# A change to a kernel

A Trainium2 kernel in Tile for eight cores. Each change is traced through the code before it is run; then its result is given, and at the end why.

## The inputs

From the reference program:

~~~python
kernel_name = 'mk_flamingo_gated_d1_seqx_r8_c419df'
~~~

The reference program's inputs, by name, type and shape, before any split over the cores:

~~~text
x: bfloat16 [8, 256, 128]
ctx_1024: bfloat16 [8, 512, 128]
g_xattn: bfloat16 [1]
g_ffn: bfloat16 [1]
L0_xattn_ln_gamma: bfloat16 [128]
L0_xattn_ln_beta: bfloat16 [128]
L0_xattn_w_q: bfloat16 [128, 1024]
L0_xattn_w_kv: bfloat16 [128, 2048]
L0_xattn_w_out: bfloat16 [1024, 128]
L0_xattn_b_out: bfloat16 [128]
L0_xattn_gate: bfloat16 [1]
L0_ffn_gate_w: bfloat16 [128, 8]
L0_ffn_w1: bfloat16 [8, 128, 512]
L0_ffn_w2: bfloat16 [8, 512, 128]
~~~

## The kernel

This version passes the check below.

~~~python
import math
from concourse import bass, mybir
from concourse.libnrt import PhysicalAddress, get_dma_mask_from_physical, logical_to_physical_core_id
_AX = ("core_a", "core_b", "hbm")
F32 = mybir.dt.float32
BF = mybir.dt.bfloat16
I32 = mybir.dt.int32
ACT = mybir.ActivationFunctionType
ALU = mybir.AluOpType
ENG = mybir.EngineType
X = mybir.AxisListType.X
def input_shard_spec():
    return {"x": (_AX, None, None), "ctx_1024": (_AX, None, None)}
def kernel(tc, ins, outs):
    nc = tc.nc
    out = outs[0]
    V, S, G, T = nc.vector, nc.scalar, nc.gpsimd, nc.tensor
    NP = 8
    CAP = 160.0
    EPS = 1e-5
    with (
        tc.manual_schedule(engines={ENG.PE, ENG.Activation, ENG.DVE}),
        tc.sbuf_pool(name="const", bufs=1) as cp,
        tc.sbuf_pool(name="work", bufs=3) as wp,
        tc.psum_pool(name="ps_j", bufs=3) as psj,
    ):
        S.preload_act_table_set("natural_log_exp_and_others")
        x_sb = cp.tile([128, 2, 128], BF, name="x_sb")
        ctx_sb = cp.tile([128, 4, 128], BF, name="ctx_sb")
        wqa = cp.tile([128, 256], BF, name="wqa")
        wqb = cp.tile([128, 768], BF, name="wqb")
        wka = cp.tile([128, 256], BF, name="wka")
        wkb = cp.tile([128, 768], BF, name="wkb")
        wv = cp.tile([128, 1024], BF, name="wv")
        wo = cp.tile([128, 8, 128], BF, name="wo")
        w1 = cp.tile([128, 8, 512], BF, name="w1")
        w2 = cp.tile([128, 8, 4, 128], BF, name="w2")
        gw = cp.tile([128, 8], BF, name="gw")
        gb = cp.tile([128, 2], BF, name="gb")
        brow = cp.tile([1, 128], BF, name="brow")
        bcol = cp.tile([128, 1], BF, name="bcol")
        gta = cp.tile([128, 2], BF, name="gta")
        gtf = cp.tile([128, 1], BF, name="gtf")
        nc.sync.dma_start(out=x_sb[:], in_=ins["x"][0].rearrange("(p q) d -> p q d", q=2))
        nc.scalar.dma_start(out=ctx_sb[:], in_=ins["ctx_1024"][0].rearrange("(p k) d -> p k d", k=4))
        nc.sync.dma_start(out=wka[:], in_=ins["L0_xattn_w_kv"][:, 0:256])
        nc.scalar.dma_start(out=gb[:, 0:1], in_=ins["L0_xattn_ln_gamma"][:].unsqueeze(1))
        nc.sync.dma_start(out=gb[:, 1:2], in_=ins["L0_xattn_ln_beta"][:].unsqueeze(1))
        nc.sync.dma_start(out=wqa[:], in_=ins["L0_xattn_w_q"][:, 0:256])
        nc.sync.dma_start(out=wv[:], in_=ins["L0_xattn_w_kv"][:, 1024:2048])
        nc.sync.dma_start(out=wkb[:], in_=ins["L0_xattn_w_kv"][:, 256:1024])
        nc.sync.dma_start(out=wqb[:], in_=ins["L0_xattn_w_q"][:, 256:1024])
        nc.sync.dma_start(out=wo[:], in_=ins["L0_xattn_w_out"].rearrange("(c p) d -> p c d", p=128))
        nc.sync.dma_start(out=bcol[:], in_=ins["L0_xattn_b_out"][:].unsqueeze(1))
        nc.sync.dma_start(out=w1[:], in_=ins["L0_ffn_w1"].rearrange("e d f -> d e f"))
        nc.sync.dma_start(out=w2[:], in_=ins["L0_ffn_w2"].rearrange("e (p c) d -> p e c d", c=4))
        ident = cp.tile([128, 128], BF, name="ident")
        tri = cp.tile([128, 128], BF, name="tri")
        ones = cp.tile([128, 256], BF, name="ones")
        onef = cp.tile([128, 1], F32, name="onef")
        gg = cp.tile([128, 18], BF, name="gg")
        warm = cp.tile([128, 512], BF, name="warm")
        wgt = cp.tile([128, 2, 8], F32, name="wgt")
        eps1 = cp.tile([128, 1], F32, name="eps1")
        eps2 = cp.tile([128, 1], F32, name="eps2")
        every = cp.tile([128, 8, 256], BF, name="every")
        allc = cp.tile([1, 8, 8], BF, name="allc")
        rmask = cp.tile([1, 8, 128], BF, name="rmask")
        vaug = cp.tile([128, 4, 16, 66], BF, name="vaug")
        V.memset(ones[:], 1.0)
        V.memset(warm[:], 0.0)
        V.memset(eps1[:], EPS)
        V.memset(eps2[:], EPS * EPS)
        V.memset(onef[:], 1.0)
        V.memset(vaug[:, :, :, 64:65], 1.0)
        V.memset(gg[:, 8:9], 1.0 / 128)
        V.memset(gg[:, 17:18], 0.0)
        G.dma_start(out=gta[:, 0:1], in_=ins["g_xattn"][:].partition_broadcast(128))
        G.dma_start(out=gta[:, 1:2], in_=ins["L0_xattn_gate"][:].partition_broadcast(128))
        G.affine_select(out=ident[:], in_=ones[:, 0:128], compare_op=ALU.is_equal, fill=0.0, base=0, pattern=[[-1, 128]], channel_multiplier=1)
        G.dma_start(out=brow[:], in_=ins["L0_xattn_b_out"][:].unsqueeze(0))
        G.dma_start(out=gw[:], in_=ins["L0_ffn_gate_w"][:, :])
        G.dma_start(out=gtf[:], in_=ins["g_ffn"][:].partition_broadcast(128))
        pid = nc.partition_id()
        tabd = nc.inline_tensor(_rank_table(), name="rank_table")
        G.dma_start(out=rmask[:], in_=tabd[bass.ds(pid, 1), :].rearrange("a (r e) -> a r e", e=128))
        def warmup(n, cols=512):
            d = psj.tile([128, 512], F32, name="wu", tag="pj")
            for i in range(n):
                T.matmul(d[:, 0:cols], ones[:, 0:128], warm[:, 0:cols], start=True, stop=True)
        warmup(5)
        ctxT = cp.tile([128, 512], BF, name="ctxT")
        tp = psj.tile([128, 4, 128], BF, name="tp", tag="pj")
        for k in range(4):
            T.transpose(tp[:, k, :], ctx_sb[:, k, :], ident[:])
        st = cp.tile([128, 2, 6], F32, name="st")
        mv = cp.tile([128, 2, 2], F32, name="mv")
        r1 = cp.tile([128, 2], F32, name="r1")
        xh = cp.tile([128, 2, 128], BF, name="xh")
        xc = cp.tile([128, 2, 128], BF, name="xc")
        for q in range(2):
            V.bn_stats(st[:, q, :], x_sb[:, q, :])
        for q in range(2):
            V.bn_aggr(mv[:, q, :], st[:, q, :])
        S.activation(r1[:], mv[:, :, 1], ACT.Ln, bias=eps2[:], scale=1.0 + EPS)
        S.activation(r1[:], r1[:], ACT.Exp, scale=-0.5)
        S.copy(ctxT[:], tp[:].rearrange("p a b -> p (a b)"))
        gbf = cp.tile([128, 2], F32, name="gbf")
        for q in range(2):
            V.tensor_scalar(xh[:, q, :], x_sb[:, q, :], mv[:, q, 0:1], r1[:, q:q + 1], op0=ALU.subtract, op1=ALU.mult)
        V.tensor_copy(gbf[:], gb[:])
        for q in range(2):
            G.tensor_scalar(xc[:, q, :], x_sb[:, q, :], mv[:, q, 0:1], None, op0=ALU.subtract)
        tga = cp.tile([128, 2], F32, name="tga")
        tgf = cp.tile([128, 1], F32, name="tgf")
        gx = cp.tile([128, 1], F32, name="gx")
        def tanh(dst, src):
            S.activation(dst[:], src[:], ACT.Exp, scale=2.0)
            S.activation(dst[:], dst[:], ACT.Ln, bias=onef[:])
            S.activation(dst[:], dst[:], ACT.Exp, scale=-1.0)
            G.tensor_scalar(dst[:], dst[:], -2.0, 1.0, op0=ALU.mult, op1=ALU.add)
        tanh(tga, gta)
        G.tensor_tensor(gx[:], tga[:, 0:1], tga[:, 1:2], op=ALU.mult)
        for q in range(2):
            ks = slice(q * 64, q * 64 + 64)
            G.affine_select(out=tri[ks].rearrange("p (a b) -> p a b", a=2), in_=ones[ks, 0:128].rearrange("p (a b) -> p a b", a=2), compare_op=ALU.is_ge, fill=0.0, base=-q, pattern=[[1, 2], [2, 64]], channel_multiplier=-2)
        G.iota(wgt[:], pattern=[[0, 2], [-1, 8]], base=8, channel_multiplier=0, allow_small_or_imprecise_dtypes=True)
        G.memset(allc[:], 0.0)
        wsa = cp.tile([128, 8, 64], F32, name="wsa")
        wsb = cp.tile([128, 8, 32], F32, name="wsb")
        woc = cp.tile([128, 8, 128], BF, name="woc")
        G.tensor_tensor(wsa[:], wo[:, :, 0:64], wo[:, :, 64:128], op=ALU.add)
        a, b, n = wsa, wsb, 32
        while n >= 1:
            G.tensor_tensor(b[:, :, 0:n], a[:, :, 0:n], a[:, :, n:2 * n], op=ALU.add)
            a, b, n = b, a, n // 2
        G.tensor_scalar(a[:, :, 0:1], a[:, :, 0:1], 1.0 / 128, None, op0=ALU.mult)
        G.tensor_tensor(woc[:], wo[:], a[:, :, 0:1].to_broadcast([128, 8, 128]), op=ALU.subtract)
        G.memset(every[:], 0.0)
        xT = cp.tile([128, 256], BF, name="xT")
        qT = cp.tile([128, NP, 256], BF, name="qT")
        kT = cp.tile([128, NP, 512], BF, name="kT")
        recall = cp.tile([128, NP, 2, 2, 1], F32, name="recall")
        aTall = cp.tile([128, NP, 2, 128], BF, name="aTall")
        x2 = cp.tile([128, 2, 128], F32, name="x2")
        xcT = cp.tile([128, 256], BF, name="xcT")
        xr = cp.tile([128, 256], BF, name="xr")
        bh = cp.tile([1, 18], BF, name="bh")
        bc = cp.tile([1, 128], BF, name="bc")
        woT = cp.tile([128, 8, 128], BF, name="woT")
        wgg = cp.tile([128, 8, 18], BF, name="wgg")
        pts, pvs, ats = {}, {}, {}
        def proj_k(p, ev=None):
            a = psj.tile([128, 512], F32, name="kq", tag="pj")
            w = wka[:, p * 128:(p + 1) * 128] if p < 2 else wkb[:, (p - 2) * 128:(p - 1) * 128]
            T.matmul(a[:], w, ctxT[:], start=True, stop=True)
            (ev or V.tensor_copy)(kT[:, p, :], a[:])
        def proj_q(p, n=2, ev=None):
            b = psj.tile([128, n, 256], F32, name="qq", tag="pj")
            for i in range(n):
                r = p + i
                w = wqa[:, r * 128:(r + 1) * 128] if r < 2 else wqb[:, (r - 2) * 128:(r - 1) * 128]
                T.matmul(b[:, i], w, xT[:], start=True, stop=True)
            (ev or V.tensor_copy)(qT[:, p:p + n, :], b[:])
        def proj_v(j, kk):
            a = psj.tile([128, 2, 4, 64], F32, name="vv", tag="pj")
            for i in range(2):
                k = kk * 2 + i
                T.matmul(a[:, i], ctxT[:, k * 128:(k + 1) * 128], wv[:, j * 256:j * 256 + 256], start=True, stop=True)
            V.tensor_scalar(vaug[:, kk * 2:kk * 2 + 2, j * 4:j * 4 + 4, 0:64], a[:], gx[:], None, op0=ALU.mult)
        with (
            tc.psum_pool(name="ps_s", bufs=2) as pss,
            tc.psum_pool(name="ps_o", bufs=1) as pso,
        ):
            opT = pso.tile([128, 256], F32, name="opT", tag="op")
            def smm(p, kh):
                sc = pss.tile([128, 2, 2, 256], F32, name="sc", tag="sc")
                for i in range(2):
                    kc = kh * 2 + i
                    for h in range(2):
                        T.matmul(sc[:, h, i, :], kT[h * 64:h * 64 + 64, p, kc * 128:(kc + 1) * 128], qT[h * 64:h * 64 + 64, p, :], start=True, stop=True)
                pts[p, kh] = sc
            def sexp(p, kh):
                pt = wp.tile([128, 2, 2, 256], BF, name="pt", tag="pt", bufs=5)
                S.activation(pt[:], pts[p, kh][:], ACT.Exp, scale=0.125)
                pts[p, kh] = pt
            def pvmm(p, kh):
                if kh == 0:
                    pvs[p] = psj.tile([128, 2, 2, 65], F32, name="pv", tag="pj")
                pv, pt = pvs[p], pts[p, kh]
                for i in range(2):
                    kc = kh * 2 + i
                    for h in range(2):
                        for q in range(2):
                            first = kh == 0 and i == 0 and h == 0 and q == 0
                            T.matmul(pv[:, q, h, :], pt[:, h, i, q * 128:(q + 1) * 128], vaug[:, kc, 2 * p + h, 0:65], start=first, stop=(kc == 3), skip_group_check=True)
            def norm(p):
                pv = pvs[p]
                V.reciprocal(recall[:, p], pv[:, :, :, 64:65])
                at = wp.tile([128, 2, 2, 64], BF, name="at", tag="at")
                V.tensor_tensor(at[:], pv[:, :, :, 0:64], recall[:, p].to_broadcast([128, 2, 2, 64]), op=ALU.mult)
                ats[p] = at
            def outp(p, copy=True):
                at = ats[p]
                ta = psj.tile([128, 2, 128], BF, name="ta", tag="pj")
                for q in range(2):
                    T.transpose(ta[:, q, :], at[:, q, :, :].rearrange("p h d -> p (h d)"), ident[:])
                if copy:
                    V.tensor_copy(aTall[:, p], ta[:])
                ats[p] = ta
            def outT(p):
                if p == 0:
                    T.matmul(opT[:], bc[:], ones[0:1, :], start=True, stop=False, skip_group_check=True)
                    for q in range(2):
                        T.matmul(opT[:].rearrange("p (h q j) -> p q h j", h=2, q=2)[:, q], xc[:, q, :], ident[:].rearrange("p (h j) -> p h j", h=2), start=False, stop=False, skip_group_check=True)
                T.matmul(opT[:], woc[:, p, :], aTall[:, p].rearrange("p a b -> p (a b)"), start=False, stop=(p == NP - 1), skip_group_check=True)
            def logits(lg, p):
                for q in range(2):
                    if p < 0:
                        T.matmul(lg[:, q, :], ones[0:1, 0:128], bh[:], start=(q == 0), stop=False, skip_group_check=True)
                        T.matmul(lg[:, q, :], xr[:, q * 128:(q + 1) * 128], gg[:], start=False, stop=False, skip_group_check=True)
                    else:
                        T.matmul(lg[:, q, :], aTall[:, p, q, :], wgg[:, p, :], start=False, stop=(p == NP - 1), skip_group_check=True)
            warmup(1)
            tx = psj.tile([128, 2, 128], BF, name="tx", tag="pj")
            for q in range(2):
                T.transpose(tx[:, q, :], xh[:, q, :], ident[:])
            V.tensor_scalar(xT[:].rearrange("p (h q j) -> p q h j", h=2, q=2), tx[:].rearrange("p q (h j) -> p q h j", h=2), gbf[:, 0:1], gbf[:, 1:2], op0=ALU.mult, op1=ALU.add)
            proj_k(0, S.copy)
            txr = pss.tile([128, 2, 128], BF, name="txr", tag="sc")
            for q in range(2):
                T.transpose(txr[:, q, :], x_sb[:, q, :], ident[:])
            S.copy(xr[:].rearrange("p (h q j) -> p q h j", h=2, q=2), txr[:].rearrange("p q (h j) -> p q h j", h=2))
            proj_q(0, 1)
            proj_k(1, None)
            smm(0, 0)
            sexp(0, 0)
            proj_v(0, 0)
            proj_q(1, 1)
            smm(0, 1)
            sexp(0, 1)
            proj_v(0, 1)
            proj_k(2)
            bf = cp.tile([1, 128], F32, name="bf")
            bg = cp.tile([1, 9], F32, name="bg")
            def small():
                bs = cp.tile([1, 1], F32, name="bs")
                V.tensor_scalar(bf[:], brow[:], gx[0:1, :], 0.0, op0=ALU.mult, op1=ALU.add, accum_out=bs[:])
                G.tensor_scalar(bs[:], bs[:], 1.0 / 128, None, op0=ALU.mult)
                G.tensor_scalar(bc[:], bf[:], bs[:], None, op0=ALU.subtract)
            def small2():
                gf = cp.tile([128, 8], F32, name="gf")
                gm = psj.tile([128, 8], F32, name="gm", tag="pj")
                T.matmul(gm[:], ones[:, 0:128], gw[:], start=True, stop=True)
                V.scalar_tensor_tensor(gf[:], gm[:], -1.0 / 128, gw[:], op0=ALU.mult, op1=ALU.add)
                G.tensor_copy(gg[:, 0:8], gf[:])
                G.tensor_tensor(gg[:, 9:17], gf[:], gg[:, 0:8], op=ALU.subtract)
            def small3():
                gm = psj.tile([1, 9], F32, name="gm", tag="pj")
                T.matmul(gm[:], bcol[:], gg[:, 0:9], start=True, stop=False)
                T.matmul(gm[:], bcol[:], gg[:, 9:18], start=False, stop=True)
                V.tensor_scalar(bg[:], gm[:], gx[0:1, :], None, op0=ALU.mult)
                G.tensor_copy(bh[:, 0:9], bg[:])
                G.tensor_tensor(bh[:, 9:18], bg[:], bh[:, 0:9], op=ALU.subtract)
            def wot(i):
                tw = psj.tile([128, 4, 128], BF, name="tw", tag="pj")
                for c in range(4):
                    T.transpose(tw[:, c, :], wo[:, i * 4 + c, :], ident[:])
                S.copy(woT[:, i * 4:i * 4 + 4, :], tw[:])
            def wog():
                wp_ = psj.tile([128, 8, 18], F32, name="wp_", tag="pj")
                for c in range(8):
                    T.matmul(wp_[:, c, :], woT[:, c, :], gg[:], start=(c == 0), stop=True, skip_group_check=True)
                wf = cp.tile([128, 8, 9], F32, name="wf")
                V.tensor_reduce(wf[:], wp_[:].rearrange("p c (h e) -> p c e h", h=2), axis=X, op=ALU.add)
                G.tensor_copy(wgg[:, :, 0:9], wf[:])
                G.tensor_tensor(wgg[:, :, 9:18], wf[:], wgg[:, :, 0:9], op=ALU.subtract)
            before = {p: [lambda p=p: proj_k(p + 2)] for p in range(1, 6)}
            after = {
                0: [small, lambda: proj_v(1, 0), lambda: proj_q(3, 1, S.copy)],
                1: [lambda: proj_v(1, 1), lambda: proj_q(4, 2, S.copy)],
                2: [small2, lambda: proj_v(2, 0)],
                3: [lambda: proj_v(2, 1), lambda: proj_q(6, 2, S.copy)],
                4: [lambda: proj_v(3, 0), lambda: wot(0)],
                5: [lambda: proj_v(3, 1), lambda: wot(1), small3],
                6: [wog, lambda: tanh(tgf, gtf)],
            }
            for p in range(NP - 1):
                smm(p + 1, 0)
                sexp(p + 1, 0)
                smm(p + 1, 1)
                if p == 0:
                    proj_q(2, 1, S.copy)
                sexp(p + 1, 1)
                if p > 0:
                    outp(p - 1)
                for f in before.get(p, []):
                    f()
                pvmm(p, 0)
                pvmm(p, 1)
                norm(p)
                for f in after.get(p, []):
                    f()
            p = NP - 1
            pvmm(p, 0)
            outp(p - 1)
            pvmm(p, 1)
            lg = psj.tile([128, 2, 18], F32, name="lg", tag="pj")
            wz = psj.tile([128, 512], F32, name="wz", tag="pj")
            def fill(n, cols):
                for i in range(n):
                    T.matmul(wz[:, 0:cols], ones[:, 0:128], warm[:, 0:cols], start=True, stop=True)
            g1 = cp.tile([128, NP * 4], F32, name="g1")
            g2 = cp.tile([128, NP * 4], F32, name="g2")
            good = cp.tile([128, 1], F32, name="good")
            ngood = cp.tile([1, 1], I32, name="ngood")
            rcf = recall[:].rearrange("p a b c d -> p (a b c d)")
            pv = pvs[p]
            V.reciprocal(recall[:, p], pv[:, :, :, 64:65])
            tas, tz = [], []
            for q in range(2):
                at = wp.tile([128, 2, 64], BF, name="at", tag="at")
                V.tensor_tensor(at[:], pv[:, q, :, 0:64], recall[:, p, q].to_broadcast([128, 2, 64]), op=ALU.mult)
                tas.append(at)
                if q == 0:
                    V.tensor_scalar(g1[:], rcf, 1e-30, None, op0=ALU.is_ge)
            V.scalar_tensor_tensor(g2[:], rcf, 1e30, g1[:], op0=ALU.is_le, op1=ALU.mult, accum_out=good[:])
            for i in range(0, 5):
                outT(i)
            for q in range(2):
                ta = pss.tile([128, 128], BF, name="ta", tag="sc")
                T.transpose(ta[:], tas[q][:].rearrange("p h d -> p (h d)"), ident[:])
                tz.append(ta)
                outT(5 + q)
            gp = psj.tile([1, 1], F32, name="gp", tag="pj")
            T.matmul(gp[:], good[:], onef[:], start=True, stop=True)
            for q in range(2):
                V.tensor_copy(aTall[:, p, q], tz[q][:])
            S.copy(ngood[:], gp[:])
            for i in range(-1, 3):
                logits(lg, i)
            outT(p)
            S.copy(xcT[:], opT[:])
            for i in range(3, NP):
                logits(lg, i)
            fill(1, 128)
            flag = nc.values_load(ngood[:], min_val=0, max_val=128 * NP * 4, skip_runtime_bounds_check_because="the value is only compared, never used as an address")
            with tc.If(flag < 128 * NP * 4):
                _exact_attention(tc, nc, cp, pss, psj, NP, qT, kT, vaug, ident, aTall)
                logits(lg, -1)
                for p in range(NP):
                    outT(p)
                    logits(lg, p)
                S.copy(xcT[:], opT[:])
        with (
            tc.psum_pool(name="ps_h", bufs=3) as psh,
            tc.psum_pool(name="ps_y", bufs=2) as psy,
        ):
            st2 = cp.tile([128, 2, 6], F32, name="st2")
            mv2 = cp.tile([128, 2, 2], F32, name="mv2")
            r2 = cp.tile([128, 2], F32, name="r2")
            lv = cp.tile([128, 2], F32, name="lv")
            lgs = cp.tile([128, 2, 9], F32, name="lgs")
            mx = cp.tile([128, 2, 1], F32, name="mx")
            ls = cp.tile([128, 2, 8], F32, name="ls")
            eq = cp.tile([128, 2, 8], F32, name="eq")
            m2 = cp.tile([128, 2, 1], F32, name="m2")
            oh = cp.tile([128, 2, 8], BF, name="oh")
            ohf = cp.tile([128, 2, 8], F32, name="ohf")
            ohw = cp.tile([128, 2, 8], F32, name="ohw")
            cnt = cp.tile([1, 8], BF, name="cnt")
            pe = cp.tile([128, 2, 8], F32, name="pe")
            pr = cp.tile([128, 2], F32, name="pr")
            rt = cp.tile([128, 2], F32, name="rt")
            rs = cp.tile([128, 2], F32, name="rs")
            lw = cp.tile([128, 2], F32, name="lw")
            ps_ = cp.tile([128, 2, 8], F32, name="ps_")
            pos = cp.tile([128, 2, 1], F32, name="pos")
            wt = cp.tile([128, 2], F32, name="wt")
            yacc = cp.tile([128, 2, 128], F32, name="yacc")
            y = cp.tile([128, 2, 128], BF, name="y")
            NS = 16
            hbs, yps, yts = {}, {}, {}
            def ffn1(s, dve=False):
                q, e = divmod(s, 8)
                h = psh.tile([128, 4, 128], F32, name="h", tag="h")
                for c in range(4):
                    T.matmul(h[:, c, :], w1[:, e, c::4], xcT[:, q * 128:(q + 1) * 128], start=True, stop=True)
                hb = wp.tile([128, 4, 128], BF, name="hb", tag="hb", bufs=6)
                if dve:
                    V.tensor_scalar_max(hb[:], h[:], 0.0)
                else:
                    S.activation(hb[:], h[:], ACT.Relu)
                hbs[s] = hb
            def ffn2(s):
                e = s % 8
                if s < 8 and s % 4 == 0:
                    yt = psy.tile([128, 4, 128], F32, name="yp", tag="yp")
                    for i in range(4):
                        yps[s + i] = yt[:, i, :]
                    yts[s // 4] = yt
                elif s in (8, 9, 12, 14):
                    yps[s] = psj.tile([128, 128], F32, name="yj", tag="pj")[:]
                elif s >= 8:
                    yps[s] = psy.tile([128, 128], F32, name="yp", tag="yp")[:]
                for c in range(4):
                    T.matmul(yps[s], hbs[s][:, c, :], w2[:, e, c, :], start=(c == 0 and (s >= 8 or s % 4 == 0)), stop=(c == 3), skip_group_check=True)
            def comb4(t):
                z = wp.tile([128, 4, 128], F32, name="z", tag="z", bufs=2)
                V.tensor_tensor(z[:], yts[t][:], ohf[:, 0, t * 4:t * 4 + 4].unsqueeze(2).to_broadcast([128, 4, 128]), op=ALU.mult)
                G.tensor_tensor(z[:, 0:2], z[:, 0:2], z[:, 2:4], op=ALU.add)
                if t == 0:
                    G.tensor_tensor(yacc[:, 0, :], z[:, 0], z[:, 1], op=ALU.add)
                else:
                    G.tensor_tensor(z[:, 0], z[:, 0], z[:, 1], op=ALU.add)
                    G.tensor_tensor(yacc[:, 0, :], z[:, 0], yacc[:, 0, :], op=ALU.add)
            def comb(s):
                e = s - 8
                dst = y[:, 1, :] if s == NS - 1 else yacc[:, 1, :]
                src = x2[:, 1, :] if s == 8 else yacc[:, 1, :]
                V.scalar_tensor_tensor(dst, yps[s], ohw[:, 1, e:e + 1], src, op0=ALU.mult, op1=ALU.add)
            ffn1(0)
            tx2 = psj.tile([128, 2, 128], BF, name="tx2", tag="pj")
            for q in range(2):
                T.transpose(tx2[:, q, :], xcT[:, q * 128:(q + 1) * 128], ident[:])
            V.tensor_reduce(lgs[:], lg[:].rearrange("p q (h e) -> p q e h", h=2), axis=X, op=ALU.add)
            V.reduce_max(mx[:], lgs[:, :, 0:8], axis=X)
            V.tensor_tensor(ls[:], lgs[:, :, 0:8], mx[:].to_broadcast([128, 2, 8]), op=ALU.subtract)
            V.scalar_tensor_tensor(eq[:], ls[:], 0.0, wgt[:], op0=ALU.is_ge, op1=ALU.mult)
            V.bn_stats(st2[:, 0, :], tx2[:, 0, :])
            V.reduce_max(m2[:], eq[:], axis=X)
            V.bn_stats(st2[:, 1, :], tx2[:, 1, :])
            V.tensor_tensor(oh[:], wgt[:], m2[:].to_broadcast([128, 2, 8]), op=ALU.is_equal)
            V.bn_aggr(mv2[:, 0, :], st2[:, 0, :])
            V.tensor_tensor(ohf[:], wgt[:], m2[:].to_broadcast([128, 2, 8]), op=ALU.is_equal)
            V.bn_aggr(mv2[:, 1, :], st2[:, 1, :])
            ffn1(1)
            ffn1(2)
            ffn2(0)
            cn = psj.tile([128, 8], F32, name="cn", tag="pj")
            for q in range(2):
                T.matmul(cn[:], ones[:, 0:128], oh[:, q, :], start=(q == 0), stop=(q == 1))
            V.tensor_copy(cnt[:], cn[0:1, :])
            for q in range(2):
                V.tensor_scalar(x2[:, q, :], tx2[:, q, :], lgs[:, q, 8:9], None, op0=ALU.add)
            with tc.collective(replica_groups=[list(range(8))], shared_outs=[allc[:]], sems=1) as cc:
                inc = cc.remote_dma_broadcast_einops(allc[:], cnt[:], remote_sem=cc.sems[0], repeat="R p c -> S p R c")
                cc.wait_inc(cc.sems[0], inc, acquire=[allc[:]])
            ffn1(3)
            ffn2(1)
            ffn1(4)
            ffn2(2)
            S.activation(lv[:], mv2[:, :, 1], ACT.Ln, bias=eps1[:])
            S.activation(r2[:], lv[:], ACT.Exp, scale=-0.5)
            G.tensor_scalar(rt[:], r2[:], tgf[:], None, op0=ALU.mult)
            ffn1(5, True)
            cu = psj.tile([128, 2, 8], F32, name="cu", tag="pj")
            for q in range(2):
                T.matmul(cu[:, q, :], tri[:], oh[:, q, :], start=(q == 0), stop=False, skip_group_check=True)
            T.matmul(cu[:, 1, :], ones[:, 0:128], oh[:, 0, :], start=False, stop=False, skip_group_check=True)
            for q in range(2):
                S.activation(pe[:, q, :], ls[:, q, :], ACT.Exp, scale=r2[:, q:q + 1], accum_out=pr[:, q:q + 1])
            ffn2(3)
            comb4(0)
            V.reciprocal(rs[:], pr[:])
            V.tensor_tensor(lw[:], rs[:], rt[:], op=ALU.mult)
            for s in range(6, NS):
                ffn1(s)
                ffn2(s - 2)
                if s == 6:
                    for r in range(8):
                        T.matmul(cu[:], rmask[:, r, :], allc[:, r, :].unsqueeze(1).to_broadcast([1, 2, 8]), start=False, stop=(r == 7), skip_group_check=True)
                    V.tensor_mul(ps_[:], cu[:], ohf[:])
                    V.reduce_sum(pos[:], ps_[:], axis=X)
                    V.scalar_tensor_tensor(wt[:], pos[:, :, 0], CAP, lw[:], op0=ALU.is_le, op1=ALU.mult)
                    V.tensor_tensor(ohw[:], ohf[:], wt[:].unsqueeze(2).to_broadcast([128, 2, 8]), op=ALU.mult)
                if s == 9:
                    comb4(1)
                if s >= 10:
                    comb(s - 2)
                if s == 13:
                    V.scalar_tensor_tensor(y[:, 0, :], yacc[:, 0, :], wt[:, 0:1], x2[:, 0, :], op0=ALU.mult, op1=ALU.add)
            for s in range(NS - 2, NS):
                ffn2(s)
                comb(s)
        with tc.collective(replica_groups=[list(range(8))], shared_outs=[every[:]], sems=2) as cc:
            for hf in range(2):
                hs = slice(hf * 64, hf * 64 + 64)
                for arm in tc.SwitchCoreId([mybir.EngineType.Pool], n=128):
                    r = arm.logical % 8
                    dst = logical_to_physical_core_id(arm.logical - r)
                    pa = PhysicalAddress.from_phys(dst)
                    mask = get_dma_mask_from_physical(int(arm) % 128, dst)
                    for q in range(2):
                        cc.remote_dma(every[hs, r, q * 128:(q + 1) * 128], y[q * 64:q * 64 + 64, hf, :], remote_sem=cc.sems[hf], pid=pa.pnc, routing_id=pa.rid, dma_engine_mask=mask)
                    if r == 0:
                        total = 0
                        for rr in range(8):
                            src = logical_to_physical_core_id(arm.logical + rr)
                            total += 2 * bin(get_dma_mask_from_physical(src, dst)).count("1")
                        cc.wait_inc(cc.sems[hf], total, acquire=[every[hs]])
                nc.sync.dma_start(out=out[:, hf * 128:(hf + 1) * 128, :].rearrange("r (p q) d -> p r (q d)", q=2), in_=every[hs])
def _exact_attention(tc, nc, cp, pss, psj, NP, qT, kT, vaug, ident, aTall):
    V, S, T = nc.vector, nc.scalar, nc.tensor
    kp = cp.tile([128, 512], BF, name="f_kp")
    qp = cp.tile([128, 256], BF, name="f_qp")
    vp = cp.tile([128, 4, 2, 66], BF, name="f_vp")
    at = cp.tile([128, 2, 2, 64], BF, name="f_at")
    mx = cp.tile([128, 1], F32, name="f_mx")
    rl = cp.tile([128, 1], F32, name="f_rl")
    pf = cp.tile([128, 4, 128], BF, name="f_pf")
    pT = cp.tile([128, 4, 128], BF, name="f_pT")
    with tc.For_i(0, NP) as i:
        V.tensor_copy(kp[:], kT[:, bass.ds(i, 1), :].rearrange("p a b -> p (a b)"))
        V.tensor_copy(qp[:], qT[:, bass.ds(i, 1), :].rearrange("p a b -> p (a b)"))
        V.tensor_copy(vp[:, :, :, 0:65], vaug[:, :, bass.ds(i * 2, 2), 0:65])
        for q in range(2):
            for h in range(2):
                hs = slice(h * 64, h * 64 + 64)
                sc = pss.tile([128, 512], F32, name="f_sc", tag="sc")
                T.matmul(sc[:], qp[hs, q * 128:(q + 1) * 128], kp[hs, :], start=True, stop=True)
                V.reduce_max(mx[:], sc[:], axis=X)
                V.tensor_scalar_mul(mx[:], mx[:], -0.125)
                S.activation(pf[:].rearrange("p a b -> p (a b)"), sc[:], ACT.Exp, bias=mx[:], scale=0.125)
                tp = pss.tile([128, 4, 128], BF, name="f_tp", tag="sc")
                for k in range(4):
                    T.transpose(tp[:, k, :], pf[:, k, :], ident[:])
                V.tensor_copy(pT[:], tp[:])
                pv = pss.tile([128, 65], F32, name="f_pv", tag="sc")
                for k in range(4):
                    T.matmul(pv[:], pT[:, k, :], vp[:, k, h, 0:65], start=(k == 0), stop=(k == 3))
                V.reciprocal(rl[:], pv[:, 64:65])
                V.tensor_scalar(at[:, q, h, :], pv[:, 0:64], rl[:], None, op0=ALU.mult)
        ta = pss.tile([128, 2, 128], BF, name="f_ta", tag="sc")
        for q in range(2):
            T.transpose(ta[:, q, :], at[:, q, :, :].rearrange("p h d -> p (h d)"), ident[:])
        V.tensor_copy(aTall[:, bass.ds(i, 1), :, :].rearrange("p a b c -> p (a b) c"), ta[:])
def _rank_table():
    import ml_dtypes
    import numpy as np
    t = np.zeros((8, 1024), ml_dtypes.bfloat16)
    for r in range(8):
        t[r, : r * 128] = 1.0
    return t
~~~

## The check

Each version is built for the chip and then run in the instruction-level simulator with its race detector on. The run must end, and the outputs must be finite and agree with the reference within bounds. A version can fail by a data race, a semaphore race, a deadlock, NaN or inf, wrong values, a read of memory that it has not written, or a refusal by the build. The simulator fills memory that was never written with NaN and refuses most reads of bytes that still belong to an earlier tile. Tile gives a tile its slot at its first write; tiles of one tag take their slots in the order in which the code first writes them, while other ready work may be reordered; a deadlock over slots is found when the kernel is built. The race detector takes semaphore waits and drains, with what follows from them, as order. Queue order serves between TensorE's matmuls and transposes, except in the row-tile case below; on another engine it does not order a compute instruction's write after an earlier compute instruction's read, whatever the distance. It also counts as data races, when nothing orders them, two engines on one PSUM bank and 32-partition quadrant, reads included; two matmuls from different row tiles of one tiling mode into one bank and quadrant; and two Pool instructions in which different Q7 cores both read or both write the same 16 partitions, the cores being counted from each operand's start partition. A wait on an engine's compute instruction covers its earlier compute instructions. Most reads of SBUF or PSUM bytes last written under another tensor's name are refused, padding included.

## Change 1, to the kernel above

~~~diff
--- before.py
+++ after.py
@@ -22,7 +22,7 @@
         tc.manual_schedule(engines={ENG.PE, ENG.Activation, ENG.DVE}),
         tc.sbuf_pool(name="const", bufs=1) as cp,
         tc.sbuf_pool(name="work", bufs=3) as wp,
-        tc.psum_pool(name="ps_j", bufs=3) as psj,
+        tc.psum_pool(name="ps_j", bufs=4) as psj,
     ):
         S.preload_act_table_set("natural_log_exp_and_others")
         x_sb = cp.tile([128, 2, 128], BF, name="x_sb")
@@ -37,7 +37,6 @@
         w2 = cp.tile([128, 8, 4, 128], BF, name="w2")
         gw = cp.tile([128, 8], BF, name="gw")
         gb = cp.tile([128, 2], BF, name="gb")
-        brow = cp.tile([1, 128], BF, name="brow")
         bcol = cp.tile([128, 1], BF, name="bcol")
         gta = cp.tile([128, 2], BF, name="gta")
         gtf = cp.tile([128, 1], BF, name="gtf")
@@ -51,7 +50,6 @@
         nc.sync.dma_start(out=wkb[:], in_=ins["L0_xattn_w_kv"][:, 256:1024])
         nc.sync.dma_start(out=wqb[:], in_=ins["L0_xattn_w_q"][:, 256:1024])
         nc.sync.dma_start(out=wo[:], in_=ins["L0_xattn_w_out"].rearrange("(c p) d -> p c d", p=128))
-        nc.sync.dma_start(out=bcol[:], in_=ins["L0_xattn_b_out"][:].unsqueeze(1))
         nc.sync.dma_start(out=w1[:], in_=ins["L0_ffn_w1"].rearrange("e d f -> d e f"))
         nc.sync.dma_start(out=w2[:], in_=ins["L0_ffn_w2"].rearrange("e (p c) d -> p e c d", c=4))
         ident = cp.tile([128, 128], BF, name="ident")
@@ -59,6 +57,11 @@
         ones = cp.tile([128, 256], BF, name="ones")
         onef = cp.tile([128, 1], F32, name="onef")
         gg = cp.tile([128, 18], BF, name="gg")
+        gxg = cp.tile([128, 18], BF, name="gxg")
+        gf = cp.tile([128, 9], F32, name="gf")
+        gfx = cp.tile([128, 9], F32, name="gfx")
+        bcc = cp.tile([128, 1], F32, name="bcc")
+        bcb = cp.tile([128, 128], BF, name="bcb")
         warm = cp.tile([128, 512], BF, name="warm")
         wgt = cp.tile([128, 2, 8], F32, name="wgt")
         eps1 = cp.tile([128, 1], F32, name="eps1")
@@ -73,12 +76,11 @@
         V.memset(eps2[:], EPS * EPS)
         V.memset(onef[:], 1.0)
         V.memset(vaug[:, :, :, 64:65], 1.0)
-        V.memset(gg[:, 8:9], 1.0 / 128)
-        V.memset(gg[:, 17:18], 0.0)
+        V.memset(gf[:, 8:9], 1.0 / 128)
         G.dma_start(out=gta[:, 0:1], in_=ins["g_xattn"][:].partition_broadcast(128))
         G.dma_start(out=gta[:, 1:2], in_=ins["L0_xattn_gate"][:].partition_broadcast(128))
         G.affine_select(out=ident[:], in_=ones[:, 0:128], compare_op=ALU.is_equal, fill=0.0, base=0, pattern=[[-1, 128]], channel_multiplier=1)
-        G.dma_start(out=brow[:], in_=ins["L0_xattn_b_out"][:].unsqueeze(0))
+        G.dma_start(out=bcol[:], in_=ins["L0_xattn_b_out"][:].unsqueeze(1))
         G.dma_start(out=gw[:], in_=ins["L0_ffn_gate_w"][:, :])
         G.dma_start(out=gtf[:], in_=ins["g_ffn"][:].partition_broadcast(128))
         pid = nc.partition_id()
@@ -145,8 +147,6 @@
         x2 = cp.tile([128, 2, 128], F32, name="x2")
         xcT = cp.tile([128, 256], BF, name="xcT")
         xr = cp.tile([128, 256], BF, name="xr")
-        bh = cp.tile([1, 18], BF, name="bh")
-        bc = cp.tile([1, 128], BF, name="bc")
         woT = cp.tile([128, 8, 128], BF, name="woT")
         wgg = cp.tile([128, 8, 18], BF, name="wgg")
         pts, pvs, ats = {}, {}, {}
@@ -170,9 +170,7 @@
             V.tensor_scalar(vaug[:, kk * 2:kk * 2 + 2, j * 4:j * 4 + 4, 0:64], a[:], gx[:], None, op0=ALU.mult)
         with (
             tc.psum_pool(name="ps_s", bufs=2) as pss,
-            tc.psum_pool(name="ps_o", bufs=1) as pso,
         ):
-            opT = pso.tile([128, 256], F32, name="opT", tag="op")
             def smm(p, kh):
                 sc = pss.tile([128, 2, 2, 256], F32, name="sc", tag="sc")
                 for i in range(2):
@@ -208,16 +206,18 @@
                 if copy:
                     V.tensor_copy(aTall[:, p], ta[:])
                 ats[p] = ta
-            def outT(p):
-                if p == 0:
-                    T.matmul(opT[:], bc[:], ones[0:1, :], start=True, stop=False, skip_group_check=True)
+            def outT(opT, p):
+                if p < 0:
                     for q in range(2):
-                        T.matmul(opT[:].rearrange("p (h q j) -> p q h j", h=2, q=2)[:, q], xc[:, q, :], ident[:].rearrange("p (h j) -> p h j", h=2), start=False, stop=False, skip_group_check=True)
-                T.matmul(opT[:], woc[:, p, :], aTall[:, p].rearrange("p a b -> p (a b)"), start=False, stop=(p == NP - 1), skip_group_check=True)
+                        T.matmul(opT[:].rearrange("p (h q j) -> p q h j", h=2, q=2)[:, q], xc[:, q, :], ident[:].rearrange("p (h j) -> p h j", h=2), start=(q == 0), stop=False, skip_group_check=True)
+                else:
+                    T.matmul(opT[:], woc[:, p, :], aTall[:, p].rearrange("p a b -> p (a b)"), start=False, stop=(p == NP - 1), skip_group_check=True)
+            def evx(opT):
+                S.activation(xcT[:], opT[:], ACT.Identity, bias=bcc[:])
             def logits(lg, p):
                 for q in range(2):
                     if p < 0:
-                        T.matmul(lg[:, q, :], ones[0:1, 0:128], bh[:], start=(q == 0), stop=False, skip_group_check=True)
+                        T.matmul(lg[:, q, :], bcb[:], gxg[:], start=(q == 0), stop=False, skip_group_check=True)
                         T.matmul(lg[:, q, :], xr[:, q * 128:(q + 1) * 128], gg[:], start=False, stop=False, skip_group_check=True)
                     else:
                         T.matmul(lg[:, q, :], aTall[:, p, q, :], wgg[:, p, :], start=False, stop=(p == NP - 1), skip_group_check=True)
@@ -241,27 +241,19 @@
             sexp(0, 1)
             proj_v(0, 1)
             proj_k(2)
-            bf = cp.tile([1, 128], F32, name="bf")
-            bg = cp.tile([1, 9], F32, name="bg")
             def small():
-                bs = cp.tile([1, 1], F32, name="bs")
-                V.tensor_scalar(bf[:], brow[:], gx[0:1, :], 0.0, op0=ALU.mult, op1=ALU.add, accum_out=bs[:])
-                G.tensor_scalar(bs[:], bs[:], 1.0 / 128, None, op0=ALU.mult)
-                G.tensor_scalar(bc[:], bf[:], bs[:], None, op0=ALU.subtract)
-            def small2():
-                gf = cp.tile([128, 8], F32, name="gf")
-                gm = psj.tile([128, 8], F32, name="gm", tag="pj")
-                T.matmul(gm[:], ones[:, 0:128], gw[:], start=True, stop=True)
-                V.scalar_tensor_tensor(gf[:], gm[:], -1.0 / 128, gw[:], op0=ALU.mult, op1=ALU.add)
-                G.tensor_copy(gg[:, 0:8], gf[:])
-                G.tensor_tensor(gg[:, 9:17], gf[:], gg[:, 0:8], op=ALU.subtract)
-            def small3():
-                gm = psj.tile([1, 9], F32, name="gm", tag="pj")
-                T.matmul(gm[:], bcol[:], gg[:, 0:9], start=True, stop=False)
-                T.matmul(gm[:], bcol[:], gg[:, 9:18], start=False, stop=True)
-                V.tensor_scalar(bg[:], gm[:], gx[0:1, :], None, op0=ALU.mult)
-                G.tensor_copy(bh[:, 0:9], bg[:])
-                G.tensor_tensor(bh[:, 9:18], bg[:], bh[:, 0:9], op=ALU.subtract)
+                gm = psj.tile([128, 9], F32, name="gm", tag="pj")
+                T.matmul(gm[:, 0:8], ones[:, 0:128], gw[:], start=True, stop=True)
+                T.matmul(gm[:, 8:9], ones[:, 0:128], bcol[:], start=True, stop=True)
+                V.scalar_tensor_tensor(gf[:, 0:8], gm[:, 0:8], -1.0 / 128, gw[:], op0=ALU.mult, op1=ALU.add)
+                V.scalar_tensor_tensor(bcc[:], gm[:, 8:9], -1.0 / 128, bcol[:], op0=ALU.mult, op1=ALU.add)
+                G.tensor_copy(gg[:, 0:9], gf[:])
+                G.tensor_tensor(gg[:, 9:18], gf[:], gg[:, 0:9], op=ALU.subtract)
+                G.tensor_scalar(gfx[:], gf[:], gx[:], None, op0=ALU.mult)
+                G.tensor_copy(gxg[:, 0:9], gfx[:])
+                G.tensor_tensor(gxg[:, 9:18], gfx[:], gxg[:, 0:9], op=ALU.subtract)
+                G.tensor_scalar(bcc[:], bcc[:], gx[:], None, op0=ALU.mult)
+                G.tensor_copy(bcb[:], bcol[:].to_broadcast([128, 128]))
             def wot(i):
                 tw = psj.tile([128, 4, 128], BF, name="tw", tag="pj")
                 for c in range(4):
@@ -277,12 +269,12 @@
                 G.tensor_tensor(wgg[:, :, 9:18], wf[:], wgg[:, :, 0:9], op=ALU.subtract)
             before = {p: [lambda p=p: proj_k(p + 2)] for p in range(1, 6)}
             after = {
-                0: [small, lambda: proj_v(1, 0), lambda: proj_q(3, 1, S.copy)],
-                1: [lambda: proj_v(1, 1), lambda: proj_q(4, 2, S.copy)],
-                2: [small2, lambda: proj_v(2, 0)],
+                0: [lambda: proj_v(1, 0), lambda: proj_q(3, 1, S.copy)],
+                1: [small, lambda: proj_v(1, 1), lambda: proj_q(4, 2, S.copy)],
+                2: [lambda: proj_v(2, 0)],
                 3: [lambda: proj_v(2, 1), lambda: proj_q(6, 2, S.copy)],
                 4: [lambda: proj_v(3, 0), lambda: wot(0)],
-                5: [lambda: proj_v(3, 1), lambda: wot(1), small3],
+                5: [lambda: proj_v(3, 1), lambda: wot(1)],
                 6: [wog, lambda: tanh(tgf, gtf)],
             }
             for p in range(NP - 1):
@@ -325,13 +317,15 @@
                 if q == 0:
                     V.tensor_scalar(g1[:], rcf, 1e-30, None, op0=ALU.is_ge)
             V.scalar_tensor_tensor(g2[:], rcf, 1e30, g1[:], op0=ALU.is_le, op1=ALU.mult, accum_out=good[:])
-            for i in range(0, 5):
-                outT(i)
+            opT = psj.tile([128, 256], F32, name="opT", tag="pj")
+            for i in range(-1, 4):
+                outT(opT, i)
             for q in range(2):
                 ta = pss.tile([128, 128], BF, name="ta", tag="sc")
                 T.transpose(ta[:], tas[q][:].rearrange("p h d -> p (h d)"), ident[:])
                 tz.append(ta)
-                outT(5 + q)
+                outT(opT, 4 + q)
+            outT(opT, 6)
             gp = psj.tile([1, 1], F32, name="gp", tag="pj")
             T.matmul(gp[:], good[:], onef[:], start=True, stop=True)
             for q in range(2):
@@ -339,22 +333,21 @@
             S.copy(ngood[:], gp[:])
             for i in range(-1, 3):
                 logits(lg, i)
-            outT(p)
-            S.copy(xcT[:], opT[:])
+            outT(opT, p)
+            evx(opT)
             for i in range(3, NP):
                 logits(lg, i)
             fill(1, 128)
             flag = nc.values_load(ngood[:], min_val=0, max_val=128 * NP * 4, skip_runtime_bounds_check_because="the value is only compared, never used as an address")
             with tc.If(flag < 128 * NP * 4):
                 _exact_attention(tc, nc, cp, pss, psj, NP, qT, kT, vaug, ident, aTall)
-                logits(lg, -1)
-                for p in range(NP):
-                    outT(p)
+                for p in range(-1, NP):
+                    outT(opT, p)
                     logits(lg, p)
-                S.copy(xcT[:], opT[:])
+                evx(opT)
         with (
             tc.psum_pool(name="ps_h", bufs=3) as psh,
-            tc.psum_pool(name="ps_y", bufs=2) as psy,
+            tc.psum_pool(name="ps_y", bufs=1) as psy,
         ):
             st2 = cp.tile([128, 2, 6], F32, name="st2")
             mv2 = cp.tile([128, 2, 2], F32, name="mv2")
@@ -395,11 +388,11 @@
             def ffn2(s):
                 e = s % 8
                 if s < 8 and s % 4 == 0:
-                    yt = psy.tile([128, 4, 128], F32, name="yp", tag="yp")
+                    yt = psj.tile([128, 4, 128], F32, name="yj", tag="pj") if s else psy.tile([128, 4, 128], F32, name="yp", tag="yp")
                     for i in range(4):
                         yps[s + i] = yt[:, i, :]
                     yts[s // 4] = yt
-                elif s in (8, 9, 12, 14):
+                elif s >= 8 and s not in (9, 12, 15):
                     yps[s] = psj.tile([128, 128], F32, name="yj", tag="pj")[:]
                 elif s >= 8:
                     yps[s] = psy.tile([128, 128], F32, name="yp", tag="yp")[:]
~~~

### Trace

1. The diff, in order.
 - `ps_j` goes from 3 to 4 bufs.
 - `brow` and the sync DMA of `bcol` go; `bcol` is loaded on the Pool queue instead.
 - New const tiles: `gxg`, `gf`, `gfx`, `bcc`, `bcb`. The memsets of `gg[:, 8:9]` and `gg[:, 17:18]` become one of `gf[:, 8:9]`. `bh` and `bc` go.
 - Pool `ps_o` goes; `opT` becomes a `pj` tile.
 - `outT` takes `opT`, drops the bias matmul and gets a `p < 0` arm. `evx` replaces the copy to `xcT`.
 - `logits(-1)` uses `bcb` and `gxg`.
 - `small`, `small2` and `small3` merge into `small`, placed in `after[1]`.
 - The tail order of `outT` calls and the `If` body change.
 - `ps_y` goes from 2 to 1 buf; the outputs of `ffn2` move between `psy` and `psj`.

2. PSUM space. `sc` is `[128, 2, 2, 256]` F32, 4 KiB per partition, so two banks; two bufs take 4. With `psj` at 4 the first phase takes 8 of 8 banks (before: 3+4+1). In the second phase `h` is 2 KiB, so 3 banks, plus `psy` 1 and `psj` 4, again 8. It fits exactly.

3. Could the `pj` rotation deadlock at the tail? First writes there run: pv6, `wp_`, pv7, ta6, `opT` (at `outT(opT, -1)`), `gp`, `lg` (at `logits`), `wz` (at `fill`). With four slots, `opT` follows pv6, freed by `norm(6)`. `gp` follows `wp_`, freed by the reduce in `wog`. `lg` and `wz` take the slots of pv7 and ta6; pv7's last reads are the two `at` multiplies, traced earlier on DVE and needing only PE work already issued. ta6 is freed by the copy to `aTall[:, 6]`. Each release precedes its successor in every in-order queue, so there is no cycle. `lg` and `opT` stay live through the `If`, and `_exact_attention` takes PSUM tiles only from `pss`.

4. The `pj` rotation in the FFN. `tx2` follows `opT`, last read by `evx`. `cn` follows `gp`. `cu` follows `lg`, read by the `lgs` reduce, which is traced before. The yj tile of s=4 follows `wz`. The yj of s=8, written in trip s=10, follows `tx2`, whose last readers are the `x2` adds before the loop. s=10 follows `cn`; s=11 follows `cu`, read in trip 6; s=13 follows yj4, read by `comb4(1)` in trip 9; s=14 follows yj8, read by `comb(8)` in trip 10. All are earlier, so it closes.

5. `psy` with one buffer: s=0..3 share `yt`, s=9, then 12, then 15. `ffn2(9)` runs in trip 11, long after the DVE multiply of `comb4(0)`. `ffn2(12)` runs in trip 14 after `comb(9)` in trip 11. `ffn2(15)` comes after the loop, with `comb(12)` done in trip 14. Every s in 8..15 meets exactly one arm: `s >= 8 and s not in (9, 12, 15)` or the last one. No s is left without a tile.

6. Written-bits of `opT`. At p=-1, q=0 starts and clears the bank's bits, writing the 128 columns with q=0. Does q=1 with `start=False` pick up stale data? Its columns have clear bits, so it overwrites, as the Trainium skill's PSUM page states for a matmul without `first_mm`. Then p=0 to 7 add over all 256. The calls are -1..3, then 4 and 5, then 6, then `outT(opT, p)` with p=7: each once. `aTall[:, 6]` was copied after `outp(p - 1)`, ahead of them. Inside the `If`, p=-1 starts the group again in both `opT` and `lg`, which sit in different banks, so interleaving does no harm.

7. Bits in `small`: `gm[:, 0:8]` and `gm[:, 8:9]` are both start and stop in one bank. The second clears bits, not data, and nothing accumulates later. Both DVE reads come after both matmuls; Tile's same-bank tracking orders PE against DVE. Each `scalar_tensor_tensor` has one PSUM input and one SBUF input, all from partition 0, which is legal.

8. First writers. `gf[:, 8:9]` is by memset and `gf[:, 0:8]` by DVE; then Pool writes `gg[:, 0:9]` and `gg[:, 9:18]`. Column 8 is 1/128, exact in bf16, so column 17 is 0, the removed memset's value. `wog` and `logits` read `gg` after `after[1]`. `gxg` and `bcb` are written whole by Pool in `small`, `bcc` first by DVE; `gx` is `[128, 1]` and whole. `bcol` is written by the Pool DMA before `small`. No name among `brow`, `bh`, `bc`, `bf`, `bg` remains in use.

9. Pool legality: all `small` Pool operands are SBUF tiles starting at partition 0, so each Q7 core stays on its own partitions. `gx[:]` as a pointer scalar has the form of `tgf[:]` in `rt`. The broadcast source of `bcb` has step 0, which is a read only. The in-place scale of `bcc` names the same elements. Tile puts semaphores between these dependent instructions.

10. Values. `opT` has partition d, so the removed `bc[d]` added by a K=1 matmul equals a per-partition bias. `bcc` = (b − sum(b)/128)·gx, exactly the centred, gated bias. `evx` computes `func(scale * in + bias)` with Identity, reads PSUM, writes bf16 SBUF, bias F32 `[128, 1]`: legal. By the Trainium skill's ScalarE page identity is among the fillers of every table set, so the preloaded set holds it.

11. Logits. lg[m, n] gets the sum over k of b[k]·gx·gf[k, n], hi and lo halves. That equals gx·(b·gf), as `bh` gave; column 8 gives gx·mean(b), which `x2` needs through `lgs[:, q, 8:9]`. `bcb` copies bf16 to bf16 without loss, so precision is like the earlier hi/lo split.

12. Does moving `small` to `after[1]` stall something in a circle? PE waits there for `gw` and `bcol`, both Pool DMAs issued near the start, after `ident` at most. DVE then waits for PE, and Pool for DVE. The gm slot has four bufs and short-lived predecessors. No edge leads back.

13. Growth in SBUF: five small tiles, under 500 bytes per partition, against removed rows of similar size; no concern.

14. Weighing: no step leaves a fault. The riskiest new access is `opT` in the shared `pj` rotation, kept live through the `If` next to `lg`; the four slots of `tc.psum_pool(name="ps_j", bufs=4)` go to these two, `wz` and `gp`, and their predecessors are all released earlier. The run is expected to end with matching values.

Verdict before the run: it passes the check (chance of passing: 87 in 100).

### Result

The version passed the check.

## Why change 1 passed

A near version read memory that it had not written, or went out of bounds:

~~~text
concourse.bass_interp.WorkerFailure: Worker process crashed during simulation: 1 (exit code 1), 2 (exit code 1), 3 (exit code 1), 4 (exit code 1), 5 (exit code 1), 6 (exit code 1), 7 (exit code 1), 8 (exit code 1)
Worker 1 raised RuntimeError: Attempt to read data for psum tensor yj_945 (id: 89) accessed memory that's potentially conflicting with
- opT_677 (line 320, id: 65)
(The other workers' errors are in this exception's `raised`, and on stderr.)
~~~

From that version to this one:

~~~diff
--- before.py
+++ after.py
@@ -393,5 +393,5 @@
                         yps[s + i] = yt[:, i, :]
                     yts[s // 4] = yt
-                elif s not in (9, 12, 15):
+                elif s >= 8 and s not in (9, 12, 15):
                     yps[s] = psj.tile([128, 128], F32, name="yj", tag="pj")[:]
                 elif s >= 8:
~~~

The place where this change could most easily have broken is the choice of PSUM tile in `ffn2`. For `s % 4 == 0` below 8 the first arm makes one tile `yt` and stores four slices, `yps[s + i] = yt[:, i, :]`. For s = 1, 2, 3, 5, 6, 7 no later arm may replace that slice, because `start=(c == 0 and (s >= 8 or s % 4 == 0))` is false there: those matmuls rely on the bank their group opened. The condition `elif s >= 8 and s not in (9, 12, 15)` lets them fall through.

The near version had `elif s not in (9, 12, 15)`. All six then took a fresh `yj` in `psj`, never started, while `comb4` still read the whole `yt`, three quarters of it unwritten. Its message has a read of `yj_945` meeting bytes of `opT_677`, the tile that this change put into `psj`. The message names no instruction, but its ids match a count of the PSUM tiles in the order in which the code makes them: `opT` is the 65th and the `yj` of `ffn2(1)` the 89th. Nothing but the `start=False` matmuls of s = 1 touches that tile, so the read is one of them, adding onto `opT`'s bytes.

The rule on bytes left by another tile is the check's. That a matmul without `first_mm` adds where the bit is set comes from the Trainium skill's PSUM page. The wrong sums on a chip are not run.

The trace in hindsight. Steps 4 and 5 decided it, by the rotation of `pj` and the `psy` tiles. Step 5 tested the arms for "Every s in 8..15" and did not walk s = 1, 2, 3, 5, 6, 7, where the near version failed; the new condition leaves those on their group's slice. Step 4 takes the slots as a fixed rotation, and its pair "`tx2` follows `opT`" does not fit the near version's message: the 512 bytes of `tx2` would have covered the 512 of the tile of `ffn2(1)`, which met `opT`'s bytes instead. Its conclusion that the slots close stands. Step 13 is false: "against removed rows of similar size". The five new tiles take 36 + 36 + 36 + 4 + 256 = 368 bytes per partition, and the removed `brow`, `bh`, `bc`, `bf`, `bg`, `bs` and old `gf` took 256 + 36 + 256 + 512 + 36 + 4 + 32 = 1132, so the tiles shrink. The pass settles that the slots, the single `psy` buffer among them, close when the kernel is built.

To carry over. When a chain of conditions picks the PSUM tile per index, run every index through it, including those meant to match no arm, and check each against its matmul's `start` and against who reads the shared tile.
